# A change to a kernel

A Trainium2 kernel in raw Bass. Each change is traced through the code before it is run; then its result is given, and at the end why.

## The inputs

The reference program's inputs, by name, type and shape:

~~~text
x: float32 [2, 2048, 512]
ctx_1024: float32 [2, 77, 512]
g_xattn: float32 [1]
g_ffn: float32 [1]
L0_xattn_w_q: float32 [512, 512]
L0_xattn_w_k: float32 [512, 512]
L0_xattn_w_v: float32 [512, 512]
L0_xattn_w_o: float32 [512, 512]
L0_ffn_W_fc: float32 [2048, 512]
L0_ffn_ln_w: float32 [2048]
L0_ffn_ln_b: float32 [2048]
L0_ffn_W_proj: float32 [512, 2048]
~~~

## The kernel

This version passes the check below. Parts that the changes do not touch are left out, as marked.

~~~python
import concourse.bass as bass
from concourse import mybir
from contextlib import ExitStack
P = 128
B, T, D = 2, 2048, 512
S = 77
NH, HD = 16, 32
HF = 2048
DB = D // P
HB = HF // P
NP = T // P
HS = NH * S
NJ = -(-HS // P)
HPB = P // HD
VW = HD + 1
NCHUNK = 16
CW = 2 * HF * D // P // NCHUNK
GT = 4
NG = 2 * NP // GT
AHEAD = 3
LN_EPS = 1e-5
GAMMA_EPS = 1e-6
X_SCALE = 2.0 ** 11
W_SCALE = 2.0 ** 15
Q_SHIFT = 2.0 ** -20
P_SCALE = 2.0 ** 12
# ... lines 27 to 32 stand in the diff
    return min(P, HS - P * j)
SIDE = 6
LAST = 2 * SIDE
def head_at(t, r):
    return SIDE * (r // 2) + 2 * t + r % 2 if t < DB - 1 else LAST + r
def build(nc, x, ctx_t, wq_t, wk_t, wv_t, wo_t, w_ffn, lnw, lnb, gates, out):
    f32, f16, bf16 = mybir.dt.float32, mybir.dt.float16, mybir.dt.bfloat16
    ALU = mybir.AluOpType
    ACT = mybir.ActivationFunctionType
    AX = mybir.AxisListType
    ds = bass.ds
    x_v = x.rearrange("b (i p) d -> p i b d", p=P)
# ... lines 45 to 47 left out
    with keep:
        def sb(stack, name, shape, dt=f32):
            return stack.enter_context(nc.sbuf_tensor(name, shape, dt))
        def sem(name):
            return keep.enter_context(nc.semaphore(name))
# ... lines 53 to 56 left out
        ident = sb(keep, "ident", [P, P])
# ... lines 58 to 86 left out
        Z_BANKS = (6, 0)
        def norm_x(i, for_pool=False):
# ... lines 89 to 99 left out
            nc.vector.tensor_scalar(ve[:], mv[:, i % 2, :, 1], LN_EPS, X_SCALE ** -2, ALU.add, ALU.mult).then_inc(ve_ready, 1)
        def scale_x(i):
            nc.vector.wait_ge(rs_ready, i + 1)
            for s in range(2):
                nc.vector.tensor_scalar(xn[:, s, :], xs[:, ds(i, 1), s, :].rearrange("p a n -> p (a n)"),
                                        mv[:, i % 2, s, 0:1], rs[:, s:s + 1], ALU.subtract, ALU.mult).then_inc(xn_ready, 1)
        def norm_group(g, tiles=range(GT), rest=True):
# ... lines 107 to 117 left out
            nc.vector.tensor_scalar(g_ve[:], g_mv[:, :, 1], LN_EPS, X_SCALE ** -2, ALU.add, ALU.mult).then_inc(g_ve_ready, 1)
        def scale_group(g, tiles=range(GT)):
            nc.vector.wait_ge(g_rs_ready, g)
            for tt in tiles:
                nc.vector.tensor_scalar(g_xn[:, tt, :], xs_tiles[:, ds(GT * g + tt, 1), :].rearrange("p a n -> p (a n)"),
                                        g_mv[:, tt, 0:1], g_rs[:, tt:tt + 1], ALU.subtract, ALU.mult).then_inc(g_xn_ready, 1)
# ... lines 124 to 129 left out
        with att:
            wq = sb(att, "wq", [P, 2, DB, D], f16)
            wo = sb(att, "wo", [P, 2, DB, D], f16)
# ... lines 133 to 144 left out
            sc = sb(att, "sc", [P, 8])
            osc = sb(att, "osc", [P, 1])
            psum = keep.enter_context(nc.psum_tensor("psum", [P, 8 * 512], f32))
            sc_ps = psum[:, 0:3 * 512]
            T0, T1, T2, Q, O = (psum[:, 512 * n:512 * (n + 1)] for n in range(3, 8))
            x_in, xt_prod, xt_hi, xt_ready, q_prod, q_hi, q_ready, sc_prod, sc_upper = (sem("a_" + n) for n in (
                "x_in", "xt_product", "xt_hi", "xt_ready", "q_product", "q_hi", "q_ready", "scores_product", "scores_upper"))
            maxd, shifted, expd, abs_done, wo_hi, wo_lo = (sem("a_" + n) for n in ("maxima", "scores_shifted", "exp_done", "abs_done", "wo_hi", "wo_lo"))
            wf_in = [sem(f"a_wf_in{k}") for k in range(2)]
            ax_hi, ax_lo = sem("a_x_hi"), sem("a_x_lo")
            ax_turned = [sem("a_x_turned0"), sem("a_x_turned1")]
# ... lines 156 to 161 stand in the diff
                    last = nc.tensor.transpose(to[:, k * P:(k + 1) * P], xn[:, s, k * P:(k + 1) * P], ident[:])
                last.then_inc(xt_prod, 1)
            def project_q(i, half, par, to, turned=False, between=None):
                if turned:
                    for s in range(2):
                        nc.tensor.wait_ge(ax_turned[s], 16 * i - 16)
                else:
                    nc.tensor.wait_ge(xt_ready, 2 * i + 2)
                for t in range(2 * half, 2 * half + 2):
                    if t % 2 and between is not None:
                        between()
                    for n, (a, b) in enumerate(QKV_ORDER):
                        for k in range(DB):
                            last = nc.tensor.matmul(to[:, (t % 2) * 2 * P:(t % 2 + 1) * 2 * P],
# ... lines 176 to 178 left out
            def score_tile(q, s, t, k, to):
                rows, h0 = slice(2 * HD * k, 2 * HD * (k + 1)), head_at(t, 2 * k)
                c0 = 512 * k + 2 * t * S if t < DB - 1 else 1024 + 2 * k * S
                return [(to[:, c0:c0 + 2 * S], q[rows, a, t, s * P:(s + 1) * P], kd[rows, b, s, h0 * S:(h0 + 2) * S])
                        for a, b in QKV_ORDER]
            def scores(i, s, par, to):
                nc.tensor.wait_ge(q_ready, 2 * i + 2)
                upper, lower = ([score_tile(qs[par], s, t, k, to) for t in range(DB)] for k in range(2))
# ... lines 187 to 199 left out
            def x_low(i, s, bank_):
                nc.vector.wait_ge(xt_hi, 2 * i + s + 1)
                nc.vector.tensor_tensor(xts[i][:, 1, :, s * P:(s + 1) * P], bank_[:, :].rearrange("p (k n) -> p k n", k=DB),
                                        xts[i][:, 0, :, s * P:(s + 1) * P], ALU.subtract).then_inc(xt_ready, 1)
            def q_high(i, half, par, bank_):
                nc.scalar.wait_ge(q_prod, 2 * i + half + 1)
                nc.scalar.mul(qs[par][:, 0, 2 * half:2 * half + 2, :],
                              bank_[:, :].rearrange("p (t n) -> p t n", t=2), Q_SHIFT).then_inc(q_hi, 1)
            def q_low(i, half, par, bank_):
                nc.vector.wait_ge(q_hi, 2 * i + half + 1)
                nc.vector.scalar_tensor_tensor(qs[par][:, 1, 2 * half:2 * half + 2, :].rearrange("p t n -> p (t n)"),
# ... lines 211 to 216 stand in the diff
                nc.scalar.wait_ge(ax_turned[s], 16 * i - 32)
                again = isinstance(i, int) and i >= NP
                tile = xs[:, ds(i - NP if again else i, 1), s, :].rearrange("p a n -> p (a n)")
                full = nc.scalar.activation(xn[:, s, :], tile, ACT.Identity, bias=shift[:, s:s + 1], scale=rs[:, s:s + 1])
                if again:
                    full.then_inc(g_xn_ready, 1)
                nc.scalar.activation(axh[:, s, 0, :], tile, ACT.Identity, bias=shift[:, s:s + 1],
                                     scale=rs[:, s:s + 1]).then_inc(ax_hi, 1)
            def shift_scores(tile, s, banks=sc_ps):
                nc.vector.wait_ge(sc_prod, tile + 1)
                n = 2 * tile
# ... lines 228 to 240 left out
            def exp(n, s):
                nc.scalar.wait_ge(shifted, n + 1)
                nc.scalar.activation(pr[:, s, 0:HS], pr[:, s, 0:HS], ACT.Exp, scale=esc[:]).then_inc(expd, 1)
            tmp = ExitStack()
            with tmp:
# ... lines 246 to 257 left out
                X0_BANKS, Q0_BANKS, X1_BANKS = (T2, Q), (O, THIRD), (T2, Q)
                TOPS = ((0, 2, THIRD), (2, 3, T2), (3, 5, O))
# ... lines 260 to 265 left out
                (ident_made, spread_zero, spread_made, rows_prod, rows_read, kd_zero, vs_zero, vs_ones, max_qk, max_o, max_v,
                 k_prod, v_prod, qkseq, oseq, vseq, pseq, sc_qk, sc_v, sc_o,
# ... lines 268 to 280 left out
                with nc.Block() as block:
                    @block.sync
                    def _(sp):
# ... lines 284 to 293 left out
                        sp.dma_start(wo_r, wo_t.rearrange(blocks, p=P)).then_inc(s_wo, 16)
# ... lines 295 to 301 left out
                    def _(pool):
                        g = nc.gpsimd
                        g.memset(ident[:], 0.0)
# ... lines 305 to 309 left out
                        g.affine_select(out=ident[:], in_=ident[:], compare_op=ALU.not_equal, fill=1.0, base=0,
# ... lines 311 to 315 left out
                            pool.wait_ge(ve_ready, i + 1)
                            g.tensor_tensor(rs[:], ve[:], neg_half[:, 0:2], ALU.pow).then_inc(rs_ready, 1)
                        def kd_low(h):
                            pool.wait_ge(kd_hi, h + 1)
                            if h:
                                pool.wait_ge(kd_lo, h)
                            (hi, hi4), (lo, lo4), k = kd_grid(0, h), kd_grid(1, h), k_rows(h)
                            for b in range(2):
                                g.tensor_tensor(lo[:, b], k[:, b, 0:DB - 1], hi[:, b], ALU.subtract)
                            g.tensor_tensor(lo4, k[:, :, DB - 1], hi4, ALU.subtract).then_inc(kd_lo, 1)
                        rstd(0)
                        rstd(1)
# ... lines 328 to 333 stand in the diff
                        pe.wait_ge(s_cx, 16)
                        for k in range(DB):
                            pe.wait_ge(s_wk[k], 16)
                            for t in range(DB):
                                last = mm(k_ps[:, t, :], wk_r[:, k, t * P:(t + 1) * P], cx[:, k, :],
                                          start=(k == 0 and t % 2 == 0), stop=(k == DB - 1 and t % 2 == 1), skip_group_check=True)
                        last.then_inc(k_prod, 1)
                        pe.wait_ge(ident_made, 1)
                        def top_row(n, ready, count):
                            c0, c1, bank_ = TOPS[n]
                            pe.wait_ge(ready, count)
                            for c in range(c0, c1):
                                last = mm(bank_[0:1, P * (c - c0):P * (c - c0 + 1)], mx[:, c:c + 1], ident[:],
# ... lines 347 to 356 left out
                                          start=(k == 0), stop=(k == DB - 1))
                                if k == 0 and at is not None:
                                    at()
                            last.then_inc(v_prod, 1)
                        def rows(ns):
                            for n in ns:
                                part, b, half = ROWS[n]
                                if n >= len(ROW_BANKS):
                                    pe.wait_ge(rows_read, n - len(ROW_BANKS) + 1)
                                for j in range(NJH * half, NJH * (half + 1)):
                                    for slot in range(3):
                                        h = min(heads_of(j)[0] + slot, NH - 1)
# ... lines 369 to 376 stand in the diff
                        project_v(1)
                        pe.wait_ge(wq_split, DB)
                        project_q(0, 0, 0, Q0_BANKS[0], between=lambda: top_row(1, max_v, 1))
                        spread_top(1)
                        pe.wait_ge(q_ready, 1)
                        project_q(0, 1, 0, Q0_BANKS[1], between=lambda: top_row(2, max_o, 2))
                        pe.wait_ge(sc_v, 1)
                        transpose_x(1, 0, X1_BANKS[0])
                        transpose_x(1, 1, X1_BANKS[1])
                        pe.wait_ge(kd_lo, HPB)
                        scores(0, 0, 0, sc_ps)
                        project_q(1, 0, 1, Q)
                        pe.wait_ge(shifted, 1)
                        scores(0, 1, 0, sc_ps)
                        spread_top(2)
                        pe.wait_ge(spread_made, 1)
                        pe.wait_ge(vs_lo, 1)
                        rows(range(0, 3))
# ... lines 395 to 400 stand in the diff
                        x_high(0, 0, X0_BANKS[0])
                        x_high(0, 1, X0_BANKS[1])
                        act.wait_ge(sc_qk, 1)
                        for k in range(DB):
                            a.activation(wq[:, 0, k], wq_r[:, k], ACT.Copy, scale=sc[:, 0:1]).then_inc(wq_hi, 1)
                        a.activation(ks[:], k_ps, ACT.Copy, scale=sc[:, 1:2]).then_inc(k_scaled, 1)
                        act.wait_ge(k_scaled, 1)
                        act.wait_ge(kd_zero, 2)
                        for h in range(HPB):
                            hi, hi4 = kd_grid(0, h)
                            a.copy(hi, k_rows(h)[:, :, 0:DB - 1])
                            a.copy(hi4, k_rows(h)[:, :, DB - 1]).then_inc(kd_hi, 1)
# ... lines 413 to 416 left out
                        a.activation(wk_r, wo_r, ACT.Abs, accum_out=mx[:, 3:4]).then_inc(max_o, 1)
                        q_high(0, 0, 0, Q0_BANKS[0])
                        act.wait_ge(sc_v, 1)
                        act.wait_ge(vs_ones, 1)
                        a.activation(vs[0:S, 0, :, :, 0:HD], v_ps.rearrange("p b (h c) -> p b h c", c=HD), ACT.Copy,
                                     scale=sc[0:S, 2:3]).then_inc(vs_hi, 1)
                        q_high(0, 1, 0, Q0_BANKS[1])
                        x_high(1, 0, X1_BANKS[0])
                        x_high(1, 1, X1_BANKS[1])
                        act.wait_ge(wf_in[0], 16)
                        a.activation(wf[:, 2], wf[:, 2], ACT.Abs, accum_out=asum[:, 0:1]).then_inc(abs_done, 1)
# ... lines 428 to 437 stand in the diff
                    @block.vector
                    def _(dve):
                        v = nc.vector
                        def find_top(n):
                            c0, c1, bank_ = TOPS[n]
                            dve.wait_ge(mx_row, n + 1)
                            v.tensor_reduce(tops[0:1, c0:c1], bank_[0:1, 0:P * (c1 - c0)].rearrange("p (c k) -> p c k", k=P),
                                            AX.X, ALU.max).then_inc(top_found, 1)
                        def scale_of(n, seq):
                            c0, c1, bank_ = TOPS[n]
                            dve.wait_ge(top_spread, n + 1)
# ... lines 449 to 452 left out
                            return v.tensor_scalar(sc[:, c0:c1], inv[:, c0:c1], W_SCALE, None, ALU.mult)
# ... lines 454 to 460 left out
                        for j in range(NJ):
                            for slot in range(3):
                                r = S * (heads_of(j)[0] + slot) - P * j
                                r0, r1 = max(r, 0), min(r + S, P, HS - P * j)
                                if r1 > r0:
                                    last = v.tensor_copy(spread[:, slot, P * j + r0:P * j + r1], ident[:, r0 - r:r1 - r])
# ... lines 467 to 475 left out
                        x_low(0, 0, X0_BANKS[0])
                        x_low(0, 1, X0_BANKS[1])
# ... lines 478 to 481 left out
                        for k in range(DB):
                            dve.wait_ge(wq_hi, k + 1)
                            v.scalar_tensor_tensor(wq[:, 1, k], wq_r[:, k], sc[:, 0:1], wq[:, 0, k],
                                                   ALU.mult, ALU.subtract).then_inc(wq_split, 1)
# ... lines 486 to 488 left out
                        v.tensor_tensor(prod[:, 0:1], big[:, 0:1], big[:, 1:2], ALU.mult).then_inc(pseq, 1)
                        dve.wait_ge(pseq, 1)
                        v.tensor_scalar(esc[:], prod[:, 0:1], HD ** -0.5 / (X_SCALE * W_SCALE * Q_SHIFT * W_SCALE), None, ALU.mult)
# ... lines 492 to 495 left out
                        q_low(0, 0, 0, Q0_BANKS[0])
                        dve.wait_ge(vs_hi, 1)
                        for b in range(2):
                            last = v.scalar_tensor_tensor(vs[0:S, 1, b, :, 0:HD], v_ps[:, b, :].rearrange("p (h c) -> p h c", c=HD),
                                                          sc[0:S, 2:3], vs[0:S, 0, b, :, 0:HD], ALU.mult, ALU.subtract)
                        last.then_inc(vs_lo, 1)
                        q_low(0, 1, 0, Q0_BANKS[1])
                        x_low(1, 0, X1_BANKS[0])
                        x_low(1, 1, X1_BANKS[1])
                        shift_scores(0, 0)
                        find_top(2)
                        q_low(1, 0, 1, Q)
                        scale_of(2, oseq).then_inc(sc_o, 1)
# ... lines 509 to 511 left out
                        v.tensor_tensor(prod[:, 1:2], big[:, 3:4], big[:, 2:3], ALU.mult).then_inc(pseq, 1)
                        dve.wait_ge(pseq, 2)
                        dve.wait_ge(th_done, 1)
                        v.tensor_scalar(osc[:], prod[:, 1:2], th[:, 0:1], 1.0 / (W_SCALE * W_SCALE), ALU.mult, ALU.mult)
            run = ExitStack()
            NWC = 3
            with run:
# ... lines 519 to 522 left out
                wc = [sb(run, f"wc{k}", [P, CW]) for k in range(NWC)]
# ... lines 524 to 547 left out
                w_in = [sem(f"a_w_in{k}") for k in range(NWC)]
                with nc.Block() as block:
                    @block.sync
                    def _(sp):
# ... lines 552 to 556 left out
                            sp.dma_start(wf[:, 2 - c % 2], w_ffn[2 * c:2 * c + 2].rearrange("c p n -> p c n")).then_inc(wf_in[c % 2], 16)
                        def load_chunk(c):
                            if c >= NWC:
                                sp.wait_ge(w_done, c - NWC + 1)
                            sp.dma_start(wc[c % NWC][:], w_ffn[c:c + 1].rearrange("c p n -> p (c n)")).then_inc(w_in[c % NWC], 16)
                        def turn_x(i, s):
                            sp.wait_ge(ax_lo, 2 * (i - 2) + s + 1)
                            if i < NP:
                                sp.wait_ge(q_prod, 2 * i - 2)
                                to = xts[i % 2][:, :, :, s * P:(s + 1) * P]
                            else:
                                sp.wait_ge(q_prod, 2 * NP - 2)
# ... lines 569 to 576 stand in the diff
                            if n >= 2:
                                sp.wait_ge(o_prod, n - 1)
                            sp.dma_start_transpose(ot[:, s].rearrange("p a k n -> p (a k) n"),
                                                   oh[:, s].rearrange("p a n -> p (a n)")).then_inc(o_turned[s], 16)
                        for i in range(NP):
# ... lines 582 to 587 stand in the diff
                                sp.wait_ge(x_in, 16 * i + 48)
                                load_x(i + 5)
                            if i:
                                for c in range(sum(CHUNKS[0:i - 1]), sum(CHUNKS[0:i])):
# ... lines 592 to 600 stand in the diff
                        def rstd(i):
                            pool.wait_ge(aseq, 2 * i + 2)
                            pool.wait_ge(ax_hi, 2 * i - 4)
                            g.tensor_scalar(less_mean[:], mv[:, i % 2, :, 0], -1.0, None, ALU.mult)
                            g.tensor_scalar(ve[:], mv[:, i % 2, :, 1], LN_EPS, X_SCALE ** -2, ALU.add, ALU.mult).then_inc(ve_ready, 1)
                            pool.wait_ge(ve_ready, i + 1)
                            g.tensor_tensor(rs[:], ve[:], neg_half[:, 0:2], ALU.pow).then_inc(rs_ready, 1)
                            pool.wait_ge(rs_ready, i + 1)
                            g.tensor_tensor(shift[:], less_mean[:], rs[:], ALU.mult).then_inc(shift_ready, 1)
                        def x_low(i, s):
                            pool.wait_ge(ax_hi, 2 * i - 4 + s + 1)
                            g.tensor_tensor(axh[:, s, 1, :], xn[:, s, :], axh[:, s, 0, :], ALU.subtract).then_inc(ax_lo, 1)
# ... lines 613 to 622 left out
                        def weights_below(c):
                            w = c // 8
                            pool.wait_ge(w_in[c % NWC], 16 * (c // NWC) + 16)
# ... lines 626 to 629 left out
                            g.tensor_scalar(wb[:, c % 2], wc[c % NWC][:], thr[:, 1, w:w + 1], None, ALU.is_lt).then_inc(w_cmp, 1)
                        def weight_pieces():
                            g.tensor_scalar(wsc[:], lnw_s[:], inv[:, 4:5], G_SCALE, ALU.mult, ALU.mult).then_inc(fseq, 1)
                            pool.wait_ge(fseq, 1)
                            g.tensor_copy(parts[:, :, 0], wsc[:])
                            g.tensor_copy(parts[:, :, 3], lnb_s[:]).then_inc(fseq, 1)
                            pool.wait_ge(fseq, 2)
                            g.tensor_tensor(rest[:, 0, :], wsc[:], parts[:, :, 0], ALU.subtract)
                            g.tensor_tensor(rest[:, 1, :], lnb_s[:], parts[:, :, 3], ALU.subtract).then_inc(fseq, 1)
                            pool.wait_ge(fseq, 3)
                            g.tensor_copy(parts[:, :, 1], rest[:, 0, :])
                            g.tensor_copy(parts[:, :, 4], rest[:, 1, :]).then_inc(fseq, 1)
                            pool.wait_ge(fseq, 4)
                            g.tensor_tensor(parts[:, :, 2], rest[:, 0, :], parts[:, :, 1], ALU.subtract)
                            g.tensor_tensor(parts[:, :, 5], rest[:, 1, :], parts[:, :, 4], ALU.subtract).then_inc(pieces, 1)
                        for i in range(NP):
                            for s in range(2):
# ... lines 647 to 655 stand in the diff
                                    weights_below(c)
                        weight_pieces()
                        for n in range(NL - 3, NL - 1):
                            add_branch(n)
                        group_rstd(1)
                    @block.tensor
                    def _(pe):
                        mm = nc.tensor.matmul
                        def transpose_p(n, s):
                            pe.wait_ge(expd, n + 1)
                            for c, (j0, j1) in enumerate(PT_BLOCKS):
                                if c == 1 and not (isinstance(n, int) and n == 0):
                                    pe.wait_ge(normed, n)
                                for j in range(j0, j1):
                                    last = nc.tensor.transpose(P_BANKS[c][:, (j - j0) * P:(j - j0 + 1) * P],
                                                               pr[:, s, P * j:P * (j + 1)], ident[:])
                                last.then_inc(pt_prod, 1)
                        def weigh_v(n, s):
                            first = [True, True]
                            for j in range(NJ):
# ... lines 676 to 680 left out
                                for ha, hb, side in parts:
                                    for m, (a, b) in enumerate(QKV_ORDER):
                                        final = m == 2 and (hb == 7 and j == 4 or j == NJ - 1)
                                        last = mm(V_BANKS[side][:, (ha % 8) * VW:(hb % 8 + 1) * VW],
                                                  pt[:, s, a, P * j:P * (j + 1)],
                                                  vd[:, b, s, j, (ha - h0) * VW:(hb - h0 + 1) * VW],
                                                  start=first[side], stop=final, skip_group_check=True)
                                        first[side] = False
                            last.then_inc(pv_prod, 1)
                        def transpose_o(n, s, to):
                            pe.wait_ge(normed, n + 1)
                            if to is O:
                                pe.wait_ge(x_done, n)
# ... lines 694 to 700 stand in the diff
                                pe.wait_ge(o_turned[s], 16 * pair + 16)
# ... lines 702 to 708 stand in the diff
                            if 2 in products:
                                last.then_inc(o_prod, 1)
                        def first_up(h):
                            for s in range(2):
                                pe.wait_ge(ax_turned[s], 16 * NP)
                            pe.wait_ge(w_done, NCHUNK // 2)
                            to = psum[:, 512 * Z_BANKS[h]:512 * (Z_BANKS[h] + 1)]
                            for k in range(DB):
                                for a in range(2):
                                    last = mm(to, wfc[:, k, h * P:(h + 1) * P], g_xt[:, a, k, :],
                                              start=(k == 0 and a == 0), stop=(k == DB - 1 and a == 1))
                            last.then_inc(z_prod, 1)
                        def gamma_sums(w):
                            pe.wait_ge(asum_done, w + 1)
                            mm(O[:, 0:1], ones[:], asum2[:, w:w + 1], start=True, stop=True).then_inc(g_prod, 1)
                        def half(i, s, par, n=None, gamma=None):
                            n = 2 * i + s
                            known = n if isinstance(n, int) else 4
                            pe.wait_ge(shifted, n)
                            scores(i, s, par, sc_ps)
                            if known >= 1:
                                transpose_p(n - 1, 1 - s)
                            if gamma is not None:
                                pe.wait_ge(x_done, n - 3)
                                gamma_sums(gamma)
                            pe.wait_ge(q_ready, n + 2)
                            project_q(i + 1, s, 1 - par, Q, turned=(known >= 2))
# ... lines 736 to 744 stand in the diff
                            n = NL - 1 + s
                            pe.wait_ge(shifted, n)
                            scores(NP - 1, s, 1, sc_ps)
                            transpose_p(n - 1, 1 - s)
# ... lines 749 to 754 stand in the diff
                            half(i, 1, i % 2, gamma={PW // 2: 0, PW: 1}.get(i))
                        with pe.Fori(0, TURNS) as m:
                            for k in range(2):
                                for s in range(2):
                                    half(2 * m + PW + 1 + k, s, (PW + 1 + k) % 2)
                        for i in range(PW + 1 + 2 * TURNS, NP - 1):
                            half(i, 0, i % 2)
                            half(i, 1, i % 2)
                        last_half(0)
                        last_half(1)
                        project_o(NL - 2, 1, pair=NP - 2)
                        transpose_p(NL, 1)
                        transpose_o(NL - 1, 0, O)
# ... lines 768 to 770 left out
                        project_o(NL - 1, 0, products=(0,))
                        transpose_o(NL, 1, OT_LAST)
                        project_o(NL - 1, 0, products=(1, 2))
                        first_up(1)
                        project_o(NL, 1, to=O_LAST)
                    @block.scalar
                    def _(act):
# ... lines 778 to 782 left out
                        def o_high(n, s, pair, known):
                            act.wait_ge(normed, n + 1)
                            if known >= 2:
                                act.wait_ge(o_turned[s], 16 * pair)
# ... lines 787 to 790 left out
                        def o_out(n, s, known):
                            act.wait_ge(o_prod, n + 1)
                            if known >= 2:
                                act.wait_ge(x_added, n - 1)
                            a.activation(branch[:, s, :], O[:, :], ACT.Copy, scale=osc[:]).then_inc(x_done, 1)
# ... lines 796 to 798 left out
                        def half(i, s, par, sums=False):
                            n = 2 * i + s
                            known = n if isinstance(n, int) else 8
                            if known >= 2:
                                o_high(n - 2, s, i - 1, known - 2)
                            if known >= 1:
                                p_high(n - 1, 1 - s)
                            exp(n, s)
                            q_high(i + 1, s, 1 - par, Q)
                            if known:
                                scale_x_on_act(i + AHEAD - 1 + s, 1 - s)
                            if known >= 3:
                                o_out(n - 3, 1 - s, known - 3)
                            if sums:
                                abs_sum(n - 1)
                        def last_half(s):
                            n = NL - 1 + s
                            o_high(n - 2, s, NP - 2, n - 2)
                            p_high(n - 1, 1 - s)
                            exp(n, s)
# ... lines 819 to 830 stand in the diff
                            half(i, 1, i % 2, sums=(i < PW))
                        with act.Fori(0, TURNS) as m:
                            for k in range(2):
                                for s in range(2):
                                    half(2 * m + PW + 1 + k, s, (PW + 1 + k) % 2)
                        for i in range(PW + 1 + 2 * TURNS, NP - 1):
                            half(i, 0, i % 2)
                            half(i, 1, i % 2)
                        last_half(0)
                        last_half(1)
                        o_out(NL - 2, 1, NL)
                        p_high(NL, 1)
                        o_high_last(NL - 1, 0, O)
# ... lines 844 to 846 left out
                    def _(dve):
                        v = nc.vector
                        def p_low(n, s):
                            for c, (j0, j1) in enumerate(PT_BLOCKS):
                                dve.wait_ge(pt_hi, 3 * n + c + 1)
                                v.scalar_tensor_tensor(pt[:, s, 1, P * j0:P * j1], P_BANKS[c][:, 0:P * (j1 - j0)], P_SCALE,
                                                       pt[:, s, 0, P * j0:P * j1], ALU.mult, ALU.subtract).then_inc(pt_ready, 1)
                        def norm_o(n, s):
# ... lines 855 to 858 left out
                            v.tensor_tensor(o[:, s, :].rearrange("p (a h c) -> p a h c", a=2, h=8), values,
                                            rc[:, s, :].rearrange("p (a h) -> p a h", a=2).unsqueeze(3).broadcast_to([P, 2, 8, HD]),
                                            ALU.mult).then_inc(normed, 1)
# ... lines 862 to 865 left out
                        def ternarize(c):
                            w = c // 8
                            dve.wait_ge(w_cmp, c + 1)
                            v.scalar_tensor_tensor(wt[:, c, :], wc[c % NWC][:], thr[:, 0, w:w + 1], wb[:, c % 2],
                                                   ALU.is_gt, ALU.subtract).then_inc(w_done, 1)
                        def add_branch(n, s, at):
                            dve.wait_ge(o_prod, n + 1)
                            tile = xs[:, n // 2, s, :]
                            v.scalar_tensor_tensor(tile, at[:, :], osc[:], tile, ALU.mult, ALU.add).then_inc(x_done, 1)
# ... lines 875 to 877 left out
                        def thresholds(w):
                            dve.wait_ge(g_prod, w + 1)
                            v.tensor_scalar(thr[:, 0, w:w + 1], O[:, 0:1], 1.0 / (HF * D), GAMMA_EPS, ALU.mult, ALU.add).then_inc(tseq, 1)
                            dve.wait_ge(tseq, 2 * w + 1)
                            v.tensor_scalar(thr[:, 1, w:w + 1], thr[:, 0, w:w + 1], -0.5, None, ALU.mult).then_inc(tseq, 1)
                            dve.wait_ge(tseq, 2 * w + 2)
                            v.tensor_scalar(thr[:, 0, w:w + 1], thr[:, 1, w:w + 1], -1.0, None, ALU.mult).then_inc(thr_made, 1)
# ... lines 885 to 901 left out
                        def half(i, s, par, stats, gamma=None):
                            n = 2 * i + s
                            known = n if isinstance(n, int) else 4
# ... lines 905 to 909 left out
                            if known >= 1:
                                p_low(n - 1, 1 - s)
                            if known in (2, 3):
                                for k in range(2 * s, 2 * s + 2):
                                    dve.wait_ge(wo_hi, k + 1)
                                    v.scalar_tensor_tensor(wo[:, 1, k], wo_r[:, k], sc[:, 3:4], wo[:, 0, k],
                                                           ALU.mult, ALU.subtract).then_inc(wo_lo, 1)
                            q_low(i + 1, s, 1 - par, Q)
                            if stats:
                                stats(i + 1, s)
                            if known >= 1:
                                for c in chunks_of(n - 1):
                                    ternarize(c)
                            if known >= 1:
                                norm_o(n - 1, 1 - s)
                        def last_half(s):
                            n = NL - 1 + s
                            shift_scores(n, s)
# ... lines 928 to 935 stand in the diff
                        stats_ahead(1, 0)
                        norm_o(0, 0)
                        stats_ahead(1, 1)
                        for i in range(1, PW + 1):
                            half(i, 0, i % 2, stats_ahead)
                            half(i, 1, i % 2, stats_ahead, gamma={PW // 2: 0, PW: 1}.get(i))
                        for i in range(PW + 1, NP - 1):
                            for s in range(2):
                                half(i, s, i % 2, stats_ahead if i < NP - 2 else None)
                        last_half(0)
                        last_half(1)
                        p_low(NL, 1)
                        o_low_last(NL - 1, 0, O)
# ... lines 949 to 953 left out
                        add_branch(NL - 1, 0, O)
                        add_branch(NL, 1, O_LAST)
        ffn = ExitStack()
        with ffn:
# ... lines 958 to 996 left out
            with nc.Block() as block:
                @block.sync
                def _(sp):
# ... lines 1000 to 1024 left out
                def _(pool):
# ... lines 1026 to 1054 left out
                def _(pe):
# ... lines 1056 to 1118 left out
                def _(act):
# ... lines 1120 to 1125 left out
                    def gelu(g, h, first):
# ... lines 1127 to 1129 left out
                        a_.activation(gf[:, h % GR], Z[h % NZ][:, :], ACT.Gelu, scale=1.0 / X_SCALE).then_inc(gelu_done, 1)
                    def weigh_high(g, h, first):
# ... lines 1132 to 1134 left out
                        a_.activation(gw[:, 0, h, :], gf[:, h % GR], ACT.Copy, scale=wsc[:, h:h + 1]).then_inc(gw_hi, 1)
# ... lines 1136 to 1157 left out
                def _(dve):
                    v = nc.vector
                    def x_low(g, tt):
                        dve.wait_ge(xh_ready, GT * (g - 1) + tt + 1)
                        v.tensor_tensor(xh[:, 1, tt % 2, :], g_xn[:, tt, :], xh[:, 0, tt % 2, :], ALU.subtract).then_inc(xl_ready, 1)
                    def weigh_low(g, h):
                        dve.wait_ge(gw_hi, HB * g + h + 1)
                        v.scalar_tensor_tensor(gw[:, 1, h, :], gf[:, h % GR], wsc[:, h:h + 1], gw[:, 0, h, :],
                                               ALU.mult, ALU.subtract).then_inc(gw_ready, 1)
# ... lines 1167 to 1179 left out
                    def sum_low(g, k):
                        dve.wait_ge(sums_hi, 2 * g + k + 1)
                        v.scalar_tensor_tensor(s12_half[:, 1, k, :], s12[:, k, :], S_SCALE[k], s12_half[:, 0, k, :],
                                               ALU.mult, ALU.subtract).then_inc(sums_lo, 1)
                    def moments(g):
# ... lines 1185 to 1187 left out
                        v.tensor_scalar(negm[:], SB[:, 0:GT], -1.0 / (HF * S_SCALE[0]), None, ALU.mult).then_inc(sseq, 1)
                        dve.wait_ge(sseq, 2 * g + 1)
                        v.tensor_tensor(m2[:], negm[:], negm[:], ALU.mult).then_inc(sseq, 1)
                        dve.wait_ge(sseq, 2 * g + 2)
                        v.scalar_tensor_tensor(ge[:], SB[:, GT:2 * GT], 1.0 / (HF * S_SCALE[1]), m2[:], ALU.mult, ALU.subtract).then_inc(sums_out, 1)
                        dve.wait_ge(sums_out, g + 1)
                        v.tensor_scalar(ge[:], ge[:], 0.0, LN_EPS, ALU.max, ALU.add).then_inc(ge_ready, 1)
                    def take_out(g, tt):
                        dve.wait_ge(r_prod, GT * g + tt + 1)
                        v.scalar_tensor_tensor(t1[:, tt, :], cw[:], negm[:, tt:tt + 1], R[tt][:, :], ALU.mult, ALU.add).then_inc(r_read, 1)
                    def final_scale(g):
                        dve.wait_ge(grs_ready, g + 1)
                        v.tensor_scalar(gr[:], grs[:], fsc[:], None, ALU.mult).then_inc(fin, 1)
                    def finish(g, tt, first):
# ... lines 1202 to 1208 left out
                        v.scalar_tensor_tensor(ob[:, tt % 2, :], t1[:, tt, :], gr[:, tt:tt + 1],
                                               xs_tiles[:, ds(n, 1), :].rearrange("p a n -> p (a n)"), ALU.mult, ALU.add).then_inc(ob_ready, 1)
                    def finish_in_place(g, tt):
# ... lines 1212 to 1216 left out
                        v.scalar_tensor_tensor(t1[:, tt, :], t1[:, tt, :], gr[:, tt:tt + 1],
                                               xs_tiles[:, ds(n, 1), :].rearrange("p a n -> p (a n)"), ALU.mult, ALU.add).then_inc(ob_ready, 1)
                    def group(g, par, first=False, second=False, final=False, norm_ahead=True):
                        for h in range(HB):
# ... lines 1221 to 1231 left out
                            if first and h == 4:
                                dve.wait_ge(cwb, 1)
                                v.tensor_copy(cw[:], SB[:, :])
                                v.tensor_scalar(cb[:], XB[:, :], th[:, 1:2], None, ALU.mult).then_inc(c_done, 1)
# ... lines 1236 to 1239 left out
                            if not final and h in (9, 11, 13, 15):
                                x_low(g + 1, (h - 9) // 2)
# ... lines 1242 to 1259 left out
                    v.tensor_scalar(fsc[:], big[:, 4:5], th[:, 1:2], 1.0 / G_SCALE, ALU.mult, ALU.mult)
# ... lines 1261 to 1296 left out
~~~

## The check

Each version is built for the chip and then run in the instruction-level simulator with its race detector on. The run must end, and the outputs must be finite and agree with the reference within bounds. A version can fail by a data race, a semaphore race, a deadlock, NaN or inf, wrong values, a read of memory that it has not written, or a refusal by the build. The simulator fills memory that was never written with NaN and refuses most reads of bytes that still belong to an earlier tile.

## Change 1, to the kernel above

~~~diff
--- before.py
+++ after.py
@@ -27,6 +27,7 @@
 G_SCALE = 2.0 ** 6
 S_SCALE = (2.0 ** 2, 2.0 ** -7)
 QKV_ORDER = ((0, 0), (0, 1), (1, 0))
+O_ORDER = ((0, 0), (1, 0), (0, 1))
 def heads_of(j):
     return P * j // S, min((P * j + P - 1) // S, NH - 1)
 def rows_of(j):
@@ -156,6 +157,9 @@
             wraw = wt[:].rearrange("p k n -> p (k n)").bitcast(f32).rearrange("p (w k n) -> p w k n", w=4, k=DB)
             wq_r, wk_r, wv_r, wo_r = (wraw[:, n] for n in range(4))
             wf = wt[:].rearrange("p k n -> p (k n)").bitcast(f32).rearrange("p (k a n) -> p k a n", k=4, a=2)
+            def turn_idly(count):
+                for _ in range(count):
+                    nc.tensor.matmul(O[:, 0:P], ident[:], ident[:], start=True, stop=True)
             def transpose_x(i, s, to):
                 nc.tensor.wait_ge(xn_ready, 2 * i + s + 1)
                 for k in range(DB):
@@ -211,6 +215,8 @@
                                                bank_[:, :], Q_SHIFT,
                                                qs[par][:, 0, 2 * half:2 * half + 2, :].rearrange("p t n -> p (t n)"),
                                                ALU.mult, ALU.subtract).then_inc(q_ready, 1)
+            def wo_high(k):
+                nc.gpsimd.tensor_scalar(wo[:, 0, k], wo_r[:, k], sc[:, 3:4], None, ALU.mult).then_inc(wo_hi, 1)
             def scale_x_on_act(i, s):
                 nc.scalar.wait_ge(shift_ready, i - AHEAD + 1)
                 nc.scalar.wait_ge(ax_lo, 2 * i - 5 + s)
@@ -328,6 +334,9 @@
                         for h in range(HPB):
                             kd_low(h)
                         rstd(2)
+                        pool.wait_ge(sc_o, 1)
+                        for k in range(2):
+                            wo_high(k)
                     @block.tensor
                     def _(pe):
                         mm = nc.tensor.matmul
@@ -369,8 +378,10 @@
                                         last = mm(ROW_BANKS[n % len(ROW_BANKS)][:, (3 * (j - NJH * half) + slot) * VW:][:, 0:VW],
                                                   spread[0:S, slot, P * j:P * (j + 1)], vs[0:S, part, b, h, :], start=True, stop=True)
                                 last.then_inc(rows_prod, 1)
+                        turn_idly(5)
                         transpose_x(0, 0, X0_BANKS[0])
                         transpose_x(0, 1, X0_BANKS[1])
+                        turn_idly(14)
                         top_row(0, max_qk, 2)
                         pe.wait_ge(s_wv, 16)
                         project_v(0, at=lambda: spread_top(0))
@@ -395,6 +406,8 @@
                         pe.wait_ge(q_ready, 3)
                         project_q(1, 1, 1, Q, between=lambda: rows(range(3, 6)))
                         rows(range(6, 8))
+                        pe.wait_ge(sc_o, 1)
+                        turn_idly(4)
                     @block.scalar
                     def _(act):
                         a = nc.scalar
@@ -428,10 +441,6 @@
                         exp(0, 0)
                         q_high(1, 0, 1, Q)
                         for n, (part, b, half) in enumerate(ROWS):
-                            if n == 3:
-                                act.wait_ge(sc_o, 1)
-                                for k in range(DB):
-                                    a.activation(wo[:, 0, k], wo_r[:, k], ACT.Copy, scale=sc[:, 3:4]).then_inc(wo_hi, 1)
                             act.wait_ge(rows_prod, n + 1)
                             a.copy(vd[:, part, b, NJH * half:NJH * (half + 1)].rearrange("p j c -> p (j c)"),
                                    ROW_BANKS[n % len(ROW_BANKS)][:, 0:NJH * 3 * VW]).then_inc(rows_read, 1)
@@ -569,8 +578,6 @@
                                 to = g_xt[:, :, :, (2 * (i - NP) + s) * P:(2 * (i - NP) + s + 1) * P]
                             sp.dma_start_transpose(to.rearrange("p a k n -> p (a k) n"),
                                                    axh[:, s].rearrange("p a n -> p (a n)")).then_inc(ax_turned[s], 16)
-                        for c in range(NWC):
-                            load_chunk(c)
                         def turn_o(n):
                             s = n % 2
                             sp.wait_ge(oh_lo, n + 1)
@@ -582,6 +589,8 @@
                             if i:
                                 turn_o(2 * i - 2)
                             turn_x(i + 2, 0)
+                            if i == 0:
+                                turn_x(i + 2, 1)
                             if i < PW:
                                 load_sum(2 * i + 1)
                             if i + 5 < NP:
@@ -592,9 +601,13 @@
                                     if c + NWC < NCHUNK:
                                         load_chunk(c + NWC)
                                 turn_o(2 * i - 1)
-                            turn_x(i + 2, 1)
+                            if i:
+                                turn_x(i + 2, 1)
                             if i < PW - 1:
                                 load_sum(2 * i + 2)
+                            if i == 1:
+                                for c in range(NWC):
+                                    load_chunk(c)
                     @block.gpsimd
                     def _(pool):
                         g = nc.gpsimd
@@ -647,9 +660,16 @@
                                 n = 2 * i + s
                                 if n >= 2:
                                     o_low(n - 2)
+                                if n == 0:
+                                    x_low(i + 2, 0)
+                                    x_low(i + 2, 1)
                                 if s and i + AHEAD < NP + 2:
                                     rstd(i + AHEAD)
-                                x_low(i + 2, s)
+                                if n == 1:
+                                    for k in range(2, DB):
+                                        wo_high(k)
+                                if n >= 2:
+                                    x_low(i + 2, s)
                                 if n >= 4:
                                     add_branch(n - 4)
                                 for c in chunks_of(n):
@@ -694,7 +714,7 @@
                             for k in range(DB):
                                 last = nc.tensor.transpose(to[:, k * P:(k + 1) * P], o[:, s, k * P:(k + 1) * P], ident[:])
                             last.then_inc(ot_prod, 1)
-                        def project_o(n, s, to=O, products=range(3), pair=None):
+                        def project_o(n, s, to=O, products=range(3), pair=None, first=False):
                             if pair is None:
                                 pe.wait_ge(ot_ready, n - NL + 2)
                             else:
@@ -702,7 +722,9 @@
                                 if not (isinstance(n, int) and n == 0):
                                     pe.wait_ge(x_done, n)
                             for m in products:
-                                a, b = QKV_ORDER[m]
+                                a, b = O_ORDER[m]
+                                if m == 2 and first:
+                                    pe.wait_ge(wo_lo, DB)
                                 for k in range(DB):
                                     last = mm(to[:, :], ot[:, s, a, k, :], wo[:, b, k, :],
                                               start=(m == 0 and k == 0), stop=(m == 2 and k == DB - 1))
@@ -736,9 +758,9 @@
                             if gamma is not None:
                                 pe.wait_ge(thr_made, gamma + 1)
                             if known == 3:
-                                pe.wait_ge(wo_lo, DB)
+                                pe.wait_ge(wo_hi, DB)
                             if known >= 3:
-                                project_o(n - 3, 1 - s, pair=i - 2 + s)
+                                project_o(n - 3, 1 - s, pair=i - 2 + s, first=(known == 3))
                             if known >= 1:
                                 weigh_v(n - 1, 1 - s)
                         def last_half(s):
@@ -749,6 +771,7 @@
                             project_o(n - 3, 1 - s, pair=NP - 3 + s)
                             weigh_v(n - 1, 1 - s)
                         transpose_p(0, 0)
+                        turn_idly(6)
                         weigh_v(0, 0)
                         for i in range(1, PW + 1):
                             half(i, 0, i % 2)
@@ -819,12 +842,12 @@
                             if s == 0:
                                 scale_x_on_act(NP + 1, 1)
                             o_out(n - 3, 1 - s, n - 3)
+                        q_high(1, 1, 1, Q)
                         p_high(0, 0)
                         for s in range(2):
                             act.wait_ge(xn_ready, 5 + s)
                             a.copy(axh[:, s, 0, :], xn[:, s, :]).then_inc(ax_hi, 1)
                         exp(1, 1)
-                        q_high(1, 1, 1, Q)
                         scale_x_on_act(AHEAD, 0)
                         for i in range(1, PW + 1):
                             half(i, 0, i % 2, sums=True)
@@ -928,8 +951,8 @@
                             p_low(n - 1, 1 - s)
                             norm_o(n - 1, 1 - s)
                         scale_x(2)
+                        q_low(1, 1, 1, Q)
                         p_low(0, 0)
-                        q_low(1, 1, 1, Q)
                         dve.wait_ge(x_in, 32)
                         norm_x(AHEAD, for_pool=True)
                         dve.wait_ge(aseq, 2 * AHEAD + 2)
~~~

### Trace

1. Hunks, in the diff's order.
 - `O_ORDER`: a new order of (ot part, wo part).
 - `turn_idly(count)`: PE matmuls of `ident` into `O[:, 0:P]`, bank 7, with no increment.
 - `wo_high(k)`: GpSimd writes `wo[:, 0, k]` from `wo_r` and `sc[:, 3:4]`, and increments `wo_hi`.
 - Block one, Pool: after `rstd(2)`, wait `sc_o` 1, then `wo_high(0)` and `wo_high(1)`.
 - Block one, PE: idle runs of 5, 14 and, after `sc_o`, 4.
 - Block one, ACT: the `sc_o` wait and four `wo` activations are removed.
 - Sync: `load_chunk(0..2)` moves to the end of i=1; `turn_x(2, 1)` moves ahead of `load_sum(1)`.
 - Pool, block two: both `x_low(2, s)` at n=0; `wo_high(2)` and `wo_high(3)` at n=1.
 - PE: `project_o` uses `O_ORDER`, waits `wo_hi` first and `wo_lo` before m=2; 6 idle matmuls follow `transpose_p(0, 0)`.
 - ACT and DVE preludes: `q_high(1, 1)` and `q_low(1, 1)` move forward.

2. Is `ident` written before `turn_idly(5)` reads it? In PE program order the K projection and `pe.wait_ge(ident_made, 1)` come before the helper definitions and so before `turn_idly(5)`. The line that increments `ident_made` is left out, but `top_row` also reads `ident` behind this wait. The operands are fp32 [128,128] in SBUF, and the output is 512 bytes per partition in one bank, legal for TensorE.

3. Does an early idle run destroy live data in bank 7? The printed users of O in block one are `Q0_BANKS[0]` and `TOPS[2]`, both later. The homes of `k_ps`, `v_ps` and `ROW_BANKS` are left out. For `k_ps`, the next write to O was already `project_q(0, 0)`, which waits `wq_split` 4. ACT issues the `ks` activation that reads `k_ps` after its `wq_hi` increments, so `wq_split` 4 does not cover that read; a `k_ps` in O would have raced before. `v_ps` is read as late as the `vs_lo` operations, after `q_low(0, 0, 0, Q0_BANKS[0])`, so it cannot share O either. The idle matmuls have start and stop set, and `project_q(0, 0)` starts its own group afterwards. The Trainium skill's PSUM page states that matmuls start and complete in program order, so the PE-to-PE overwrite is ordered.

4. The last idle run of block one: can it meet a reader of O? `q_high(0, 0)` and `q_low(0, 0)` are done by the wait on `q_ready` 1. `find_top(2)` reads O on DVE; `scale_of(2, oseq).then_inc(sc_o, 1)` comes after it, and any bank read inside `scale_of` feeds its final result. PE waits `sc_o` 1 before the 4 matmuls. Could `ROW_BANKS` include O? `rows(0..2)` run right after `spread_top(2)` with no wait on the DVE's use of that bank, so the first three banks cannot safely be O. A longer list would let row 3 in without a `rows_read` wait too, still without `sc_o`. The question closes as far as the printed lines reach.

5. Removing the ACT block also delays `rows_read` less: formerly `rows_read` 4 implied `sc_o`. Does anything lean on that? `rows(range(6, 8))` waits on reads of the row banks themselves, which remain waited on. The ACT copies read row banks only, behind `rows_prod`. Nothing printed loses its order.

6. `wo_high`: `wo_r` [P,512] fp32 in SBUF, output fp16 in SBUF, [P,1] scalar in SBUF; Pool already issues such `tensor_scalar` forms with an AP scalar (`thr[:, 1, w:w + 1]`). No PSUM is touched. `sc[:, 3:5]` comes from `scale_of(2)` and Pool waits `sc_o`. Is `wo_r` loaded? `max_o` comes from an ACT read of `wo_r`, `top_row(2, max_o, 2)` waits on it, and `find_top`, `spread_top` and `scale_of` follow, so `sc_o` implies the load given ACT's own wait, whose line is left out.

7. `wo_high(2)` and `wo_high(3)` run in block two: are the raw bytes still there? `wt` is 16 chunks of 1024 fp16, 32768 bytes; `wo_r` is the last 8192, chunks 12 to 15. `load_sum` writes `wf[:, 2 - c % 2]`, slots 2 and 1 only, so it misses slot 3. `ternarize(c)` writes chunks 12 to 15, on DVE, after the thresholds; the `wo_lo` operations of half i=1 precede it on DVE and wait `wo_hi` 4. Order holds.

8. `wo_hi` counts: Pool gives 1, 2 in block one and 3, 4 in block two, one engine throughout. DVE half (1,0) waits 1, 2; half (1,1) waits 3, 4. PE at known=3 waits `wo_hi` 4, runs (0,0) and (1,0), which read `wo[:, 0]`, then waits `wo_lo` 4 and runs (0,1), which reads `wo[:, 1]`. The three pairs are the same set as before. Later calls come after this wait on PE.

9. Is there a cycle there? DVE half (1,1) does `p_low(2)` and `wo_lo` before `q_low(2, 1)`. PE has issued `scores(1, 1)`, `transpose_p(2)` and `project_q(2, 1)` before `project_o(0)`. `p_low(2)` needs only the transposes and ACT. Pool reaches n=1 with `x_low(2, 0)`, `x_low(2, 1)` (`ax_hi` 1, 2 from ACT's prelude) and `rstd(3)` (`aseq` 8 from DVE's prelude). No loop.

10. Tail calls: `project_o(NL - 1, 0, products=(0,))` then `(1, 2)`. Product 1 now reads `ot` part 1 earlier than before. Both calls first wait `ot_ready` 1, the only wait that formerly guarded part 1 in m=2, and m=2 had none of its own. Covered. The `start` on m=0 and `stop` on m=2 still bracket the group.

11. Sync and x path: at i=0 `turn_x(2, 0)` waits `ax_lo` 1, `turn_x(2, 1)` waits `ax_lo` 2 and `q_prod` 2, the latter met in block one. Pool now makes both at n=0. ACT's prelude copies need `xn_ready` 6 from `scale_x(2)`, whose `rs_ready` 3 comes from block one, so nothing depends on `load_sum(1)`. The reuse `scale_x_on_act(3, 0)` waits `ax_lo` 1 and `ax_turned[0]` 16. From n=2 `x_low(i + 2, s)` keeps the sequence 3,0; 3,1; and on. A middle trip, n=9: `rstd(7)`, then `x_low(6, 1)` waits `ax_hi` 10, as before.

12. Chunk loads: could `load_chunk(3)` come before `load_chunk(0)` at i=1? That needs `CHUNKS[0]` above 0; `CHUNKS` is left out. Pool would then run `weights_below(0)` within i=0 or so, needing `thr`, whose gamma comes at i=PW // 2 and depends on later Pool work. Eight two-chunk sums make PW 4, so the first gamma is at i=2. A nonzero early entry would already hang, so chunks start later and the loads at i=1 precede them.

13. Preludes: `q_high(1, 1)` waits `q_prod` 4, met in block one; `q_low` waits `q_hi` 4 and gives `q_ready` 4, then `p_low(0)`. ACT issues `q_high` first, so DVE is not held. Bank Q is next written by `project_q(2, 0)` behind `q_ready` 4. The idle run of 6 uses O, whose first reader comes after a later PE `project_o` or `gamma_sums`. Were O among `P_BANKS`, `project_o` in later halves would already destroy the transposes before `p_high`; V banks start their groups afterwards.

14. No fault is found. The riskiest new access is the idle matmul into O at the end of block one, closed by `pe.wait_ge(sc_o, 1)`; next is the early hi-only use of `wo`, closed by `pe.wait_ge(wo_lo, DB)` at m=2. The remaining doubt lies in left-out bank assignments and `CHUNKS`. The forecast is that it passes.

Verdict before the run: it passes the check (chance of passing: 88 in 100).

### Result

The version passed the check. It also gave the right result on a Trainium2 chip.

## Why change 1 passed

A near version failed with a data race:

~~~text
PsumBankConflict: PSUM bank conflict (core 0): PE WRITE(psum) and the earlier DVE READ(psum) both use PSUM bank 7, partitions 0-31, and nothing orders them: the earlier instruction is DVE instruction #77 and engine PE is only synchronized with DVE instructions through #76.
[cut]
~~~

From that version to this one:

~~~diff
--- before.py
+++ after.py
@@ -407,4 +407,5 @@
                         project_q(1, 1, 1, Q, between=lambda: rows(range(3, 6)))
                         rows(range(6, 8))
+                        pe.wait_ge(sc_o, 1)
                         turn_idly(4)
                     @block.scalar
~~~

The place that could most easily have broken is the four idle matmuls at the end of the first block. `turn_idly` writes `O[:, 0:P]`, and O is PSUM bank 7 (`range(3, 8)`, the last of five). `TOPS[2]` also uses O, so DVE still works on that bank in `find_top(2)` and `scale_of(2, oseq)`.

PE already has `pe.wait_ge(q_ready, 3)`. The third increment comes from `q_low(1, 0, 1, Q)`, which follows `find_top(2)` on DVE, so that read is covered.

What is not covered is `scale_of(2, oseq).then_inc(sc_o, 1)`, which follows `q_low(1, 0, 1, Q)`. The near version lacks only `pe.wait_ge(sc_o, 1)`. Its message says PE is ordered through DVE #76 while DVE #77 reads bank 7. Likely #76 is that `q_low` and #77 the bank read inside `scale_of(2)`, whose body is left out.

With the wait, `sc_o` 1 follows the final result of `scale_of(2)`, so the read is over. The rule is on a skill page and in the message: TensorE writing and VectorE reading one bank and quadrant must be ordered. The Trainium skill's PSUM page says the chip does not arbitrate and raises `PSUM_COLLISION`.

The trace in hindsight. The forecast was right. Step 4 decided it: it set DVE's use of O in `find_top(2)` and `scale_of` against the four idle matmuls and closed it with the `sc_o` wait, the very line the near version lacks. It did not note that `q_ready` 3 already covers `find_top(2)`, which leaves the `scale_of` read as the exposed one.



Steps 3, 4, 12 and 13 leaned partly on left-out lines: the homes of `k_ps` and `v_ps`, `ROW_BANKS`, `CHUNKS` and `P_BANKS`. The pass settles those doubts for the simulator; the correct run on the chip showed no failure there either.

To carry over. When filler matmuls are added that write a PSUM bank, list every other engine's last read of that bank and check that a wait on PE covers each one; here a wait on one DVE result stopped one instruction short of the read that the message names.
